# A change to a kernel

A Trainium2 kernel in Tile. Each change is traced through the code before it is run; then its result is given, and at the end why.

## The inputs

From the reference program:

~~~python
kernel_name = 'mk_adj_resnorm_d2_adj_128_bdc0b7'
~~~

The reference program's inputs, by name, type and shape:

~~~text
x: float32 [32, 512, 128]
adj: float32 [512, 512]
L0_gnn_weight_1: float32 [128, 128, 7]
L1_gnn_w3_w: float32 [128, 256]
L1_gnn_w3_b: float32 [128]
L1_gnn_u3_w: float32 [128, 128]
L1_gnn_u3_b: float32 [128]
L1_gnn_w4_w: float32 [128, 256]
L1_gnn_w4_b: float32 [128]
L1_gnn_w5_w: float32 [128, 256]
L1_gnn_w5_b: float32 [128]
L1_gnn_u5_w: float32 [128, 128]
L1_gnn_u5_b: float32 [128]
~~~

## The kernel

This version passes the check below.

~~~python
from contextlib import ExitStack
import concourse.bass as bass
import concourse.tile as tile
from concourse import mybir
from concourse.masks import make_identity
from concourse._compat import with_exitstack
F32 = mybir.dt.float32
AF = mybir.ActivationFunctionType
ALU = mybir.AluOpType
PSUM = bass.MemoryType.PSUM
P = 128
NK = 4
N = NK * P
GB = 4
STEPS = 5
EPS = 1e-5
@with_exitstack
def gnn_resnorm_kernel(
    ctx: ExitStack,
    tc: tile.TileContext,
    x: bass.AP,
    adjT: bass.AP,
    w0: bass.AP,
    w3: bass.AP,
    w4: bass.AP,
    w5: bass.AP,
    u3: bass.AP,
    u5: bass.AP,
    b3: bass.AP,
    b4: bass.AP,
    b5: bass.AP,
    ub3: bass.AP,
    ub5: bass.AP,
    out: bass.AP,
):
    nc = tc.nc
    B = x.shape[0]
    NG = B // GB
    const = ctx.enter_context(tc.tile_pool(name="const", bufs=1))
    grp = ctx.enter_context(tc.tile_pool(name="grp", bufs=2))
    work = ctx.enter_context(tc.tile_pool(name="work", bufs=4))
    small = ctx.enter_context(tc.tile_pool(name="small", bufs=4))
    psum = ctx.enter_context(tc.tile_pool(name="psum", bufs=8, space=PSUM))
    def bank(name):
        return psum.tile([P, N], F32, tag="bank", name=name)
    def load_x(g):
        xg = grp.tile([P, GB, NK, P], F32, tag="xg", name=f"xg_{g}", bufs=1)
        for b in range(GB):
            nc.sync.dma_start(
                xg[:, b, :, :], x[g * GB + b].rearrange("(p k) c -> p k c", k=NK)
            )
        return xg
    x_first = load_x(0)
    ident = const.tile([P, P], F32, tag="ident", name="ident")
    make_identity(nc, ident)
    mhalf = const.tile([P, GB * NK], F32, tag="mhalf", name="mhalf")
    nc.vector.memset(mhalf, -0.5)
    w_raw = const.tile([P, P, 7], F32, tag="w_raw", name="w_raw")
    nc.scalar.dma_start(w_raw.rearrange("p o k -> p (o k)"), w0)
    wc = const.tile([P, NK, P], F32, tag="wc", name="wc")
    nc.vector.tensor_tensor(wc[:, 0, :], w_raw[:, :, 0], ident, ALU.add)
    for j in range(1, 4):
        nc.vector.tensor_tensor(wc[:, j, :], w_raw[:, :, j], w_raw[:, :, j + 3], ALU.add)
    at = const.tile([P, NK, N], F32, tag="at", name="at")
    nc.scalar.dma_start(at, adjT)
    an = grp.tile([P, NK, N], F32, tag="v", name="an")
    at2 = const.tile([P, NK, N], F32, tag="at2", name="at2")
    for km in range(NK):
        ptr = bank(f"ptr_a_{km}")
        for k in range(NK):
            nc.tensor.transpose(
                ptr[:, k * P : (k + 1) * P], at[:, k, km * P : (km + 1) * P], ident
            )
        nc.scalar.copy(an[:, km, :], ptr)
    for k in range(NK):
        pq = bank(f"pq_{k}")
        for km in range(NK):
            nc.tensor.matmul(
                pq,
                lhsT=an[:, km, k * P : (k + 1) * P],
                rhs=at[:, km, :],
                start=(km == 0),
                stop=(km == NK - 1),
            )
        nc.vector.tensor_copy(at2[:, k, :], pq)
    H = NK // 2
    B11, B12 = at[:, :H, : N // 2], at[:, :H, N // 2 :]
    B21, B22 = at[:, H:, : N // 2], at[:, H:, N // 2 :]
    T = const.tile([P, 4, H, N // 2], F32, tag="T", name="T")
    nc.vector.tensor_tensor(T[:, 0], B12, B11, ALU.subtract)
    nc.vector.tensor_tensor(T[:, 1], B22, T[:, 0], ALU.subtract)
    nc.vector.tensor_tensor(T[:, 2], B22, B12, ALU.subtract)
    nc.vector.tensor_tensor(T[:, 3], B21, T[:, 1], ALU.subtract)
    def gate_weight(src, name):
        halves = const.tile([P, 2, P], F32, tag=f"{name}_raw", name=f"{name}_raw")
        nc.scalar.dma_start(halves, src.rearrange("(h c) o -> c h o", c=P))
        w = const.tile([P, P], F32, tag=name, name=name)
        nc.vector.tensor_tensor(w, halves[:, 0, :], halves[:, 1, :], ALU.add)
        return w
    def plain(src, name):
        t = const.tile(list(src.shape), F32, tag=name, name=name)
        nc.scalar.dma_start(t, src)
        return t
    w3s, w4s, w5s = (gate_weight(s, n) for s, n in ((w3, "w3s"), (w4, "w4s"), (w5, "w5s")))
    u3s, u5s = plain(u3, "u3s"), plain(u5, "u5s")
    b3s, b4s, b5s = plain(b3, "b3s"), plain(b4, "b4s"), plain(b5, "b5s")
    ub3s, ub5s = plain(ub3, "ub3s"), plain(ub5, "ub5s")
    hv_b = const.tile([P, 1], F32, tag="hv_b", name="hv_b")
    nc.vector.tensor_tensor(hv_b, b5s, ub5s, ALU.add)
    def rstd_of(mv, n, name):
        ve = small.tile([P, n], F32, tag=f"ve{n}", name=f"ve_{name}")
        nc.vector.tensor_scalar(ve, mv[:, :, 1], EPS, None, ALU.add)
        rstd = small.tile([P, n], F32, tag=f"rstd{n}", name=f"rstd_{name}")
        nc.gpsimd.tensor_tensor(rstd, ve, mhalf[:, :n], ALU.pow)
        return rstd
    def moments(dst, src, name):
        st = small.tile([P, 6], F32, tag="st", name=f"st_{name}", bufs=8)
        nc.vector.bn_stats(st, src)
        nc.vector.bn_aggr(dst, st)
    def normalise(dst, src, mean, rstd):
        nc.vector.tensor_scalar(dst, src, mean, rstd, ALU.subtract, ALU.mult)
    def transposed(src_of, name):
        ptr = bank(f"ptr_{name}")
        for k in range(NK):
            nc.tensor.transpose(ptr[:, k * P : (k + 1) * P], src_of(k), ident)
        return ptr
    def adj_product(X, name, tag="mT", bufs=6):
        X11, X12, X21, X22 = X[:, 0, :H], X[:, 0, H:], X[:, 1, :H], X[:, 1, H:]
        S = work.tile([P, 4, H, P], F32, tag="S", name=f"S_{name}", bufs=3)
        nc.gpsimd.tensor_tensor(S[:, 0], X21, X22, ALU.add)
        nc.gpsimd.tensor_tensor(S[:, 1], S[:, 0], X11, ALU.subtract)
        nc.gpsimd.tensor_tensor(S[:, 2], X11, X21, ALU.subtract)
        nc.gpsimd.tensor_tensor(S[:, 3], X12, S[:, 1], ALU.subtract)
        HN = N // 2
        m0 = work.tile([P, N], F32, tag=tag, name=f"m0_{name}", bufs=bufs)
        m1 = work.tile([P, N], F32, tag=tag, name=f"m1_{name}", bufs=bufs)
        Q = work.tile([P, 3, HN], F32, tag="Q", name=f"Q_{name}", bufs=2)
        pa, pb, pc = (bank(f"p{i}_{name}")[:, :HN] for i in "abc")
        def product(dst, left, right, first, last):
            for k in range(H):
                nc.tensor.matmul(
                    dst,
                    lhsT=left[:, k, :],
                    rhs=right[:, k, :],
                    start=(first and k == 0),
                    stop=(last and k == H - 1),
                    skip_group_check=True,
                )
        product(pa, X11, B11, True, False)
        nc.scalar.copy(Q[:, 0], pa)
        product(pb, X12, B21, True, True)
        product(pa, S[:, 1], T[:, 1], False, False)
        nc.vector.tensor_tensor(m0[:, :HN], pb, Q[:, 0], ALU.add)
        nc.scalar.copy(Q[:, 1], pa)
        product(pc, S[:, 0], T[:, 0], True, False)
        product(pa, S[:, 2], T[:, 2], False, False)
        nc.scalar.copy(Q[:, 2], pa)
        nc.vector.tensor_tensor(m1[:, HN:], pc, Q[:, 2], ALU.add)
        product(pa, X22, T[:, 3], False, True)
        nc.scalar.copy(m1[:, :HN], pa)
        product(pc, S[:, 3], B22, False, True)
        nc.vector.tensor_tensor(m0[:, HN:], pc, Q[:, 1], ALU.add)
        return m0, m1
    def last_norm(g, b, h):
        nm = f"1_{g}_{b}"
        mv1 = small.tile([P, NK, 2], F32, tag="mv1", name=f"mv1_{nm}")
        for k in range(NK):
            moments(mv1[:, k, :], h[:, k, :], f"{nm}_{k}")
        rstd1 = rstd_of(mv1, NK, nm)
        y = work.tile([P, NK, P], F32, tag="y", name=f"y_{nm}", bufs=3)
        for k in range(NK):
            normalise(y[:, k, :], h[:, k, :], mv1[:, k, 0:1], rstd1[:, k : k + 1])
        nc.sync.dma_start(out[g * GB + b].rearrange("(p k) c -> p k c", k=NK), y)
    def layer0(g, xg, done):
        xTs, tTs = [], []
        U = grp.tile([P, NK, GB, P], F32, tag="U", name=f"U_{g}", bufs=1)
        for b in range(GB):
            if b % 2 == 0:
                tTs.extend(adj_product(xg[:, b : b + 2], f"x_{g}_{b}", "tT", 4))
                yield
            ptr = transposed(lambda k: xg[:, b, k, :], f"x_{g}_{b}")
            xT = work.tile([P, N], F32, tag="xT", name=f"xT_{g}_{b}", bufs=4)
            nc.scalar.copy(xT, ptr)
            xTs.append(xT)
            pq = bank(f"pq_{g}_{b}")
            for k in range(NK):
                c = slice(k * P, (k + 1) * P)
                nc.tensor.matmul(pq[:, c], lhsT=xT[:, c], rhs=wc[:, 2, :], start=True, stop=False)
                nc.tensor.matmul(pq[:, c], lhsT=tTs[b][:, c], rhs=wc[:, 3, :], start=False, stop=True)
            nc.vector.tensor_copy(U[:, :, b, :], pq.rearrange("p (k o) -> p k o", k=NK))
            yield
        v = grp.tile([P, NK, GB * P], F32, tag="v", name=f"v_{g}")
        mv = small.tile([P, NK * GB, 2], F32, tag="mv0", name=f"mv0_{g}")
        for ko in range(NK):
            c = slice(ko * P, (ko + 1) * P)
            py = bank(f"py_{g}_{ko}")
            for k in range(NK):
                nc.tensor.matmul(
                    py,
                    lhsT=at2[:, k, c],
                    rhs=U[:, k, :, :].rearrange("p b o -> p (b o)"),
                    start=(k == 0),
                    stop=False,
                )
            for b in range(GB):
                dst = py[:, b * P : (b + 1) * P]
                nc.tensor.matmul(dst, lhsT=xTs[b][:, c], rhs=wc[:, 0, :], start=False, stop=False)
                nc.tensor.matmul(
                    dst, lhsT=tTs[b][:, c], rhs=wc[:, 1, :], start=False, stop=(b == GB - 1)
                )
            nc.scalar.copy(v[:, ko, :], py)
            for b in range(GB):
                moments(mv[:, ko * GB + b, :], v[:, ko, b * P : (b + 1) * P], f"{g}_{ko}_{b}")
            yield
        h0 = grp.tile([P, GB, NK, P], F32, tag="h0", name=f"h0_{g}")
        rstd = rstd_of(mv, NK * GB, f"0_{g}")
        hT = []
        for b in range(GB):
            for k in range(NK):
                i = k * GB + b
                normalise(
                    h0[:, b, k, :], v[:, k, b * P : (b + 1) * P], mv[:, i, 0:1], rstd[:, i : i + 1]
                )
            ptr = transposed(lambda k: h0[:, b, k, :], f"h0_{g}_{b}")
            t = work.tile([P, N], F32, tag="hT0", name=f"hT_{g}_{b}_init", bufs=5)
            nc.scalar.copy(t, ptr)
            hT.append(t)
            yield
        done.append((h0, hT))
    def layer1(g, h0, hT):
        h = [h0[:, b : b + 2] for b in range(0, GB, 2)]
        for s in range(STEPS):
            for b in range(GB):
                nm = f"{g}_{s}_{b}"
                if b % 2 == 0:
                    m = adj_product(h[b // 2], f"h_{nm}")
                    if s < STEPS - 1:
                        h[b // 2] = work.tile([P, 2, NK, P], F32, tag="h", name=f"h_{nm}", bufs=4)
                    yield
                mT = m[b % 2]
                pu = bank(f"pu_{nm}")
                nc.tensor.matmul(pu, lhsT=u3s, rhs=hT[b], start=True, stop=True)
                uT = work.tile([P, N], F32, tag="uT", name=f"uT_{nm}", bufs=3)
                nc.scalar.activation(uT, pu, AF.Identity, bias=ub3s)
                pr = bank(f"pr_{nm}")
                nc.tensor.matmul(pr, lhsT=w4s, rhs=mT, start=True, stop=True)
                nc.vector.scalar_tensor_tensor(pr, pr, b4s, uT, ALU.add, ALU.add)
                nc.scalar.activation(pr, pr, AF.Sigmoid)
                rh = work.tile([P, N], F32, tag="rh", name=f"rh_{nm}", bufs=3)
                nc.vector.tensor_tensor(rh, pr, hT[b], ALU.mult)
                pz = bank(f"pz_{nm}")
                nc.tensor.matmul(pz, lhsT=w3s, rhs=mT, start=True, stop=True)
                nc.vector.scalar_tensor_tensor(pz, pz, b3s, uT, ALU.add, ALU.add)
                z = work.tile([P, N], F32, tag="z", name=f"z_{nm}")
                nc.scalar.activation(z, pz, AF.Sigmoid)
                ph = bank(f"ph_{nm}")
                nc.tensor.matmul(ph, lhsT=w5s, rhs=mT, start=True, stop=False)
                nc.tensor.matmul(ph, lhsT=u5s, rhs=rh, start=False, stop=True)
                nc.scalar.activation(ph, ph, AF.Tanh, bias=hv_b)
                nc.vector.tensor_tensor(ph, ph, hT[b], ALU.subtract)
                nc.vector.tensor_tensor(ph, ph, z, ALU.mult)
                hT_new = work.tile([P, N], F32, tag="hT", name=f"hT_{nm}", bufs=8)
                nc.vector.tensor_tensor(hT_new, ph, hT[b], ALU.add)
                hT[b] = hT_new
                ptr = transposed(lambda k: hT_new[:, k * P : (k + 1) * P], f"h_{nm}")
                if s < STEPS - 1:
                    nc.scalar.copy(h[b // 2][:, b % 2].rearrange("p k c -> p (k c)"), ptr)
                else:
                    hf = work.tile([P, NK, P], F32, tag="hf", name=f"hf_{nm}", bufs=2)
                    nc.vector.tensor_tensor(
                        hf.rearrange("p k c -> p (k c)"),
                        ptr,
                        h0[:, b].rearrange("p k c -> p (k c)"),
                        ALU.add,
                    )
                    last_norm(g, b, hf)
                yield
    done = []
    for _ in layer0(0, x_first, done):
        pass
    for g in range(NG):
        ahead = layer0(g + 1, load_x(g + 1), done) if g + 1 < NG else iter(())
        for i, _ in enumerate(layer1(g, *done[g])):
            if i % 2 == 1 or i > 20:
                next(ahead, None)
        for _ in ahead:
            pass
def kernel(
    x,
    adj,
    L0_gnn_weight_1,
    L1_gnn_w3_w,
    L1_gnn_w3_b,
    L1_gnn_u3_w,
    L1_gnn_u3_b,
    L1_gnn_w4_w,
    L1_gnn_w4_b,
    L1_gnn_w5_w,
    L1_gnn_w5_b,
    L1_gnn_u5_w,
    L1_gnn_u5_b,
):
    import numpy as np
    import concourse.bacc as bacc
    from concourse.bass_utils import run_bass_kernel_spmd
    x = np.asarray(x)
    adjT = np.asarray(adj).reshape(P, NK, P, NK).transpose(2, 3, 1, 0).reshape(P, NK, N)
    ins = [
        ("x", x),
        ("adjT", adjT),
        ("w0", np.asarray(L0_gnn_weight_1).reshape(P, P * 7)),
        ("w3", np.asarray(L1_gnn_w3_w).T),
        ("w4", np.asarray(L1_gnn_w4_w).T),
        ("w5", np.asarray(L1_gnn_w5_w).T),
        ("u3", np.asarray(L1_gnn_u3_w).T),
        ("u5", np.asarray(L1_gnn_u5_w).T),
        ("b3", np.asarray(L1_gnn_w3_b).reshape(P, 1)),
        ("b4", np.asarray(L1_gnn_w4_b).reshape(P, 1)),
        ("b5", np.asarray(L1_gnn_w5_b).reshape(P, 1)),
        ("ub3", np.asarray(L1_gnn_u3_b).reshape(P, 1)),
        ("ub5", np.asarray(L1_gnn_u5_b).reshape(P, 1)),
    ]
    nc = bacc.Bacc("TRN2", target_bir_lowering=False, num_devices=1)
    arrays, args = {}, []
    for name, a in ins:
        a = np.ascontiguousarray(a)
        arrays[f"in_{name}"] = a
        args.append(
            nc.dram_tensor(f"in_{name}", a.shape, mybir.dt.from_np(a.dtype), kind="ExternalInput").ap()
        )
    args.append(nc.dram_tensor("out_0", x.shape, F32, kind="ExternalOutput").ap())
    with tile.TileContext(nc) as tc:
        gnn_resnorm_kernel(tc, *args)
    r = run_bass_kernel_spmd(nc, [arrays], core_ids=[0])
    return r.results[0]["out_0"]
~~~

## The check

Each version is built for the chip and then run in the instruction-level simulator with its race detector on. The run must end, and the outputs must be finite and agree with the reference within bounds. A version can fail by a data race, a semaphore race, a deadlock, NaN or inf, wrong values, a read of memory that it has not written, or a refusal by the build. The simulator fills memory that was never written with NaN and refuses most reads of bytes that still belong to an earlier tile. Tile gives a tile its slot at its first write; tiles of one tag take their slots in the order in which the code first writes them, while other ready work may be reordered; a deadlock over slots is found when the kernel is built.

## Change 1, to the kernel above

~~~diff
--- before.py
+++ after.py
@@ -11,9 +11,30 @@
 P = 128
 NK = 4
 N = NK * P
-GB = 4
+H = NK // 2
+HN = N // 2
+WINDOW = 4
 STEPS = 5
 EPS = 1e-5
+class Order:
+    def __init__(self):
+        self.now = 0.0
+        self.tasks = []
+        self.count = 0
+    def add(self, task, ready=0.0):
+        self.tasks.append([ready, self.count, task])
+        self.count += 1
+    def run(self):
+        while self.tasks:
+            first = min(self.tasks, key=lambda t: (max(t[0], self.now), t[1]))
+            self.now = max(self.now, first[0])
+            try:
+                cost, wait = next(first[2])
+            except StopIteration:
+                self.tasks.remove(first)
+                continue
+            self.now += cost
+            first[0] = self.now + wait
 @with_exitstack
 def gnn_resnorm_kernel(
     ctx: ExitStack,
@@ -34,79 +55,79 @@
     out: bass.AP,
 ):
     nc = tc.nc
-    B = x.shape[0]
-    NG = B // GB
+    NP = x.shape[0] // 2
     const = ctx.enter_context(tc.tile_pool(name="const", bufs=1))
-    grp = ctx.enter_context(tc.tile_pool(name="grp", bufs=2))
     work = ctx.enter_context(tc.tile_pool(name="work", bufs=4))
     small = ctx.enter_context(tc.tile_pool(name="small", bufs=4))
     psum = ctx.enter_context(tc.tile_pool(name="psum", bufs=8, space=PSUM))
+    order = Order()
     def bank(name):
         return psum.tile([P, N], F32, tag="bank", name=name)
-    def load_x(g):
-        xg = grp.tile([P, GB, NK, P], F32, tag="xg", name=f"xg_{g}", bufs=1)
-        for b in range(GB):
-            nc.sync.dma_start(
-                xg[:, b, :, :], x[g * GB + b].rearrange("(p k) c -> p k c", k=NK)
-            )
+    def sb(tag, name, bufs, shape=(P, N)):
+        return work.tile(list(shape), F32, tag=tag, name=f"{tag}_{name}", bufs=bufs)
+    def load_x(q):
+        xg = sb("xg", q, 2, (P, 2, NK, P))
+        for b in range(2):
+            nc.sync.dma_start(xg[:, b], x[2 * q + b].rearrange("(p k) c -> p k c", k=NK))
         return xg
     x_first = load_x(0)
+    at = const.tile([P, NK, N], F32, tag="at", name="at")
+    for k in range(NK):
+        nc.sync.dma_start(at[:, k], adjT[:, k])
     ident = const.tile([P, P], F32, tag="ident", name="ident")
     make_identity(nc, ident)
-    mhalf = const.tile([P, GB * NK], F32, tag="mhalf", name="mhalf")
+    mhalf = const.tile([P, 2 * NK], F32, tag="mhalf", name="mhalf")
     nc.vector.memset(mhalf, -0.5)
-    w_raw = const.tile([P, P, 7], F32, tag="w_raw", name="w_raw")
-    nc.scalar.dma_start(w_raw.rearrange("p o k -> p (o k)"), w0)
+    w_raw = sb("raw", "w0", 1, (P, P, 7))
+    nc.sync.dma_start(w_raw.rearrange("p o k -> p (o k)"), w0)
     wc = const.tile([P, NK, P], F32, tag="wc", name="wc")
     nc.vector.tensor_tensor(wc[:, 0, :], w_raw[:, :, 0], ident, ALU.add)
     for j in range(1, 4):
         nc.vector.tensor_tensor(wc[:, j, :], w_raw[:, :, j], w_raw[:, :, j + 3], ALU.add)
-    at = const.tile([P, NK, N], F32, tag="at", name="at")
-    nc.scalar.dma_start(at, adjT)
-    an = grp.tile([P, NK, N], F32, tag="v", name="an")
-    at2 = const.tile([P, NK, N], F32, tag="at2", name="at2")
-    for km in range(NK):
-        ptr = bank(f"ptr_a_{km}")
-        for k in range(NK):
-            nc.tensor.transpose(
-                ptr[:, k * P : (k + 1) * P], at[:, k, km * P : (km + 1) * P], ident
-            )
-        nc.scalar.copy(an[:, km, :], ptr)
-    for k in range(NK):
-        pq = bank(f"pq_{k}")
-        for km in range(NK):
-            nc.tensor.matmul(
-                pq,
-                lhsT=an[:, km, k * P : (k + 1) * P],
-                rhs=at[:, km, :],
-                start=(km == 0),
-                stop=(km == NK - 1),
-            )
-        nc.vector.tensor_copy(at2[:, k, :], pq)
-    H = NK // 2
-    B11, B12 = at[:, :H, : N // 2], at[:, :H, N // 2 :]
-    B21, B22 = at[:, H:, : N // 2], at[:, H:, N // 2 :]
-    T = const.tile([P, 4, H, N // 2], F32, tag="T", name="T")
-    nc.vector.tensor_tensor(T[:, 0], B12, B11, ALU.subtract)
-    nc.vector.tensor_tensor(T[:, 1], B22, T[:, 0], ALU.subtract)
-    nc.vector.tensor_tensor(T[:, 2], B22, B12, ALU.subtract)
-    nc.vector.tensor_tensor(T[:, 3], B21, T[:, 1], ALU.subtract)
     def gate_weight(src, name):
-        halves = const.tile([P, 2, P], F32, tag=f"{name}_raw", name=f"{name}_raw")
-        nc.scalar.dma_start(halves, src.rearrange("(h c) o -> c h o", c=P))
+        halves = sb("half", name, 3, (P, 2, P))
+        nc.sync.dma_start(halves, src.rearrange("(h c) o -> c h o", c=P))
         w = const.tile([P, P], F32, tag=name, name=name)
         nc.vector.tensor_tensor(w, halves[:, 0, :], halves[:, 1, :], ALU.add)
         return w
     def plain(src, name):
         t = const.tile(list(src.shape), F32, tag=name, name=name)
-        nc.scalar.dma_start(t, src)
+        nc.sync.dma_start(t, src)
         return t
+    B11, B12 = at[:, :H, :HN], at[:, :H, HN:]
+    B21, B22 = at[:, H:, :HN], at[:, H:, HN:]
+    T = const.tile([P, 4, H, HN], F32, tag="T", name="T")
+    nc.vector.tensor_tensor(T[:, 0], B12, B11, ALU.subtract)
+    nc.vector.tensor_tensor(T[:, 1], B22, T[:, 0], ALU.subtract)
+    nc.vector.tensor_tensor(T[:, 2], B22, B12, ALU.subtract)
+    nc.vector.tensor_tensor(T[:, 3], B21, T[:, 1], ALU.subtract)
     w3s, w4s, w5s = (gate_weight(s, n) for s, n in ((w3, "w3s"), (w4, "w4s"), (w5, "w5s")))
     u3s, u5s = plain(u3, "u3s"), plain(u5, "u5s")
     b3s, b4s, b5s = plain(b3, "b3s"), plain(b4, "b4s"), plain(b5, "b5s")
     ub3s, ub5s = plain(ub3, "ub3s"), plain(ub5, "ub5s")
     hv_b = const.tile([P, 1], F32, tag="hv_b", name="hv_b")
     nc.vector.tensor_tensor(hv_b, b5s, ub5s, ALU.add)
+    at2 = const.tile([P, NK, N], F32, tag="at2", name="at2")
+    squared = []
+    def square():
+        an = sb("an", "", 1, (P, NK, N))
+        for km in range(NK):
+            ptr = transposed(lambda k: at[:, k, km * P : (km + 1) * P], f"a_{km}")
+            nc.scalar.copy(an[:, km, :], ptr)
+            yield 0.44, 0.0 if km < NK - 1 else 1.0
+        for k in range(NK):
+            pq = bank(f"sq_{k}")
+            for km in range(NK):
+                nc.tensor.matmul(
+                    pq,
+                    lhsT=an[:, km, k * P : (k + 1) * P],
+                    rhs=at[:, km, :],
+                    start=(km == 0),
+                    stop=(km == NK - 1),
+                )
+            nc.vector.tensor_copy(at2[:, k, :], pq)
+            yield 3.44, 0.0 if k < NK - 1 else 1.0
+        squared.append(True)
     def rstd_of(mv, n, name):
         ve = small.tile([P, n], F32, tag=f"ve{n}", name=f"ve_{name}")
         nc.vector.tensor_scalar(ve, mv[:, :, 1], EPS, None, ALU.add)
@@ -124,17 +145,20 @@
         for k in range(NK):
             nc.tensor.transpose(ptr[:, k * P : (k + 1) * P], src_of(k), ident)
         return ptr
-    def adj_product(X, name, tag="mT", bufs=6):
+    def chunk(k):
+        return slice(k * P, (k + 1) * P)
+    def block_sums(X, name):
         X11, X12, X21, X22 = X[:, 0, :H], X[:, 0, H:], X[:, 1, :H], X[:, 1, H:]
-        S = work.tile([P, 4, H, P], F32, tag="S", name=f"S_{name}", bufs=3)
+        S = sb("S", name, 3, (P, 4, H, P))
         nc.gpsimd.tensor_tensor(S[:, 0], X21, X22, ALU.add)
         nc.gpsimd.tensor_tensor(S[:, 1], S[:, 0], X11, ALU.subtract)
         nc.gpsimd.tensor_tensor(S[:, 2], X11, X21, ALU.subtract)
         nc.gpsimd.tensor_tensor(S[:, 3], X12, S[:, 1], ALU.subtract)
-        HN = N // 2
-        m0 = work.tile([P, N], F32, tag=tag, name=f"m0_{name}", bufs=bufs)
-        m1 = work.tile([P, N], F32, tag=tag, name=f"m1_{name}", bufs=bufs)
-        Q = work.tile([P, 3, HN], F32, tag="Q", name=f"Q_{name}", bufs=2)
+        return S
+    def adj_product(X, name, m, fill):
+        X11, X12, X22 = X[:, 0, :H], X[:, 0, H:], X[:, 1, H:]
+        S = block_sums(X, name)
+        Q = sb("Q", name, 3, (P, 3, HN))
         pa, pb, pc = (bank(f"p{i}_{name}")[:, :HN] for i in "abc")
         def product(dst, left, right, first, last):
             for k in range(H):
@@ -148,143 +172,167 @@
                 )
         product(pa, X11, B11, True, False)
         nc.scalar.copy(Q[:, 0], pa)
+        yield 0.86, 0.0
         product(pb, X12, B21, True, True)
+        nc.vector.tensor_tensor(m[0][:, :HN], pb, Q[:, 0], ALU.add)
+        yield 0.86, 0.2
         product(pa, S[:, 1], T[:, 1], False, False)
-        nc.vector.tensor_tensor(m0[:, :HN], pb, Q[:, 0], ALU.add)
         nc.scalar.copy(Q[:, 1], pa)
+        yield 0.86, 0.0
         product(pc, S[:, 0], T[:, 0], True, False)
+        yield 0.86, 0.0
+        yield next(fill), 0.0
         product(pa, S[:, 2], T[:, 2], False, False)
         nc.scalar.copy(Q[:, 2], pa)
-        nc.vector.tensor_tensor(m1[:, HN:], pc, Q[:, 2], ALU.add)
+        nc.vector.tensor_tensor(m[1][:, HN:], pc, Q[:, 2], ALU.add)
+        yield 0.86, 0.0
+        yield next(fill), 0.5
         product(pa, X22, T[:, 3], False, True)
-        nc.scalar.copy(m1[:, :HN], pa)
+        nc.scalar.copy(m[1][:, :HN], pa)
+        yield 0.86, 0.6
         product(pc, S[:, 3], B22, False, True)
-        nc.vector.tensor_tensor(m0[:, HN:], pc, Q[:, 1], ALU.add)
-        return m0, m1
-    def last_norm(g, b, h):
-        nm = f"1_{g}_{b}"
-        mv1 = small.tile([P, NK, 2], F32, tag="mv1", name=f"mv1_{nm}")
+        nc.vector.tensor_tensor(m[0][:, HN:], pc, Q[:, 1], ALU.add)
+        yield 0.86, 0.0
+    def last_norm(i, h):
+        mv1 = small.tile([P, NK, 2], F32, tag="mv1", name=f"mv1_{i}")
         for k in range(NK):
-            moments(mv1[:, k, :], h[:, k, :], f"{nm}_{k}")
-        rstd1 = rstd_of(mv1, NK, nm)
-        y = work.tile([P, NK, P], F32, tag="y", name=f"y_{nm}", bufs=3)
+            moments(mv1[:, k, :], h[:, k, :], f"{i}_{k}")
+        rstd1 = rstd_of(mv1, NK, f"1_{i}")
+        y = sb("y", i, 2, (P, NK, P))
         for k in range(NK):
             normalise(y[:, k, :], h[:, k, :], mv1[:, k, 0:1], rstd1[:, k : k + 1])
-        nc.sync.dma_start(out[g * GB + b].rearrange("(p k) c -> p k c", k=NK), y)
-    def layer0(g, xg, done):
-        xTs, tTs = [], []
-        U = grp.tile([P, NK, GB, P], F32, tag="U", name=f"U_{g}", bufs=1)
-        for b in range(GB):
-            if b % 2 == 0:
-                tTs.extend(adj_product(xg[:, b : b + 2], f"x_{g}_{b}", "tT", 4))
-                yield
-            ptr = transposed(lambda k: xg[:, b, k, :], f"x_{g}_{b}")
-            xT = work.tile([P, N], F32, tag="xT", name=f"xT_{g}_{b}", bufs=4)
-            nc.scalar.copy(xT, ptr)
-            xTs.append(xT)
-            pq = bank(f"pq_{g}_{b}")
+        nc.sync.dma_start(out[i].rearrange("(p k) c -> p k c", k=NK), y)
+    def pair(q, xg):
+        nm = f"x{q}"
+        tT = [sb("tT", f"{q}_{b}", 4) for b in range(2)]
+        xT = []
+        def x_transposes():
+            for b in range(2):
+                ptr = transposed(lambda k: xg[:, b, k, :], f"{nm}_{b}")
+                xT.append(sb("xT", f"{q}_{b}", 4))
+                nc.scalar.copy(xT[b], ptr)
+                yield 0.44
+        yield from adj_product(xg, nm, tT, x_transposes())
+        yield 0.0, 1.2
+        U = sb("U", q, 2, (P, NK, 2, P))
+        for b in (1, 0):
+            pq = bank(f"pq_{q}_{b}")
             for k in range(NK):
-                c = slice(k * P, (k + 1) * P)
-                nc.tensor.matmul(pq[:, c], lhsT=xT[:, c], rhs=wc[:, 2, :], start=True, stop=False)
-                nc.tensor.matmul(pq[:, c], lhsT=tTs[b][:, c], rhs=wc[:, 3, :], start=False, stop=True)
+                dst = pq[:, chunk(k)]
+                nc.tensor.matmul(dst, lhsT=xT[b][:, chunk(k)], rhs=wc[:, 2, :], start=True, stop=False)
+                nc.tensor.matmul(dst, lhsT=tT[b][:, chunk(k)], rhs=wc[:, 3, :], start=False, stop=True)
             nc.vector.tensor_copy(U[:, :, b, :], pq.rearrange("p (k o) -> p k o", k=NK))
-            yield
-        v = grp.tile([P, NK, GB * P], F32, tag="v", name=f"v_{g}")
-        mv = small.tile([P, NK * GB, 2], F32, tag="mv0", name=f"mv0_{g}")
-        for ko in range(NK):
-            c = slice(ko * P, (ko + 1) * P)
-            py = bank(f"py_{g}_{ko}")
-            for k in range(NK):
-                nc.tensor.matmul(
-                    py,
-                    lhsT=at2[:, k, c],
-                    rhs=U[:, k, :, :].rearrange("p b o -> p (b o)"),
-                    start=(k == 0),
-                    stop=False,
-                )
-            for b in range(GB):
-                dst = py[:, b * P : (b + 1) * P]
-                nc.tensor.matmul(dst, lhsT=xTs[b][:, c], rhs=wc[:, 0, :], start=False, stop=False)
-                nc.tensor.matmul(
-                    dst, lhsT=tTs[b][:, c], rhs=wc[:, 1, :], start=False, stop=(b == GB - 1)
-                )
-            nc.scalar.copy(v[:, ko, :], py)
-            for b in range(GB):
-                moments(mv[:, ko * GB + b, :], v[:, ko, b * P : (b + 1) * P], f"{g}_{ko}_{b}")
-            yield
-        h0 = grp.tile([P, GB, NK, P], F32, tag="h0", name=f"h0_{g}")
-        rstd = rstd_of(mv, NK * GB, f"0_{g}")
+            yield 1.76, 0.0
+        yield 0.0, 1.2
+        while not squared:
+            yield 0.0, 0.5
+        h0 = sb("h0", q, 5, (P, 2, NK, P))
+        for half in range(2):
+            py = bank(f"py_{q}_{half}").rearrange("p (k b o) -> p k b o", k=H, b=2)
+            v = sb("v", f"{q}_{half}", 3, (P, H, 2, P))
+            for j in range(H):
+                ko = half * H + j
+                for k in range(NK):
+                    nc.tensor.matmul(
+                        py[:, j].rearrange("p b o -> p (b o)"),
+                        lhsT=at2[:, k, chunk(ko)],
+                        rhs=U[:, k].rearrange("p b o -> p (b o)"),
+                        start=(k == 0),
+                        stop=False,
+                    )
+                for b in range(2):
+                    for w, src in ((0, xT), (1, tT)):
+                        nc.tensor.matmul(
+                            py[:, j, b],
+                            lhsT=src[b][:, chunk(ko)],
+                            rhs=wc[:, w, :],
+                            start=False,
+                            stop=(b == 1 and w == 1),
+                        )
+                yield 2.6, 0.0
+            nc.scalar.copy(v, py)
+            mv = small.tile([P, H * 2, 2], F32, tag="mv0", name=f"mv0_{q}_{half}")
+            for j in range(H):
+                for b in range(2):
+                    moments(mv[:, j * 2 + b, :], v[:, j, b], f"0_{q}_{half}_{j}_{b}")
+            rstd = rstd_of(mv, H * 2, f"0_{q}_{half}")
+            for j in range(H):
+                for b in range(2):
+                    i = j * 2 + b
+                    normalise(h0[:, b, half * H + j], v[:, j, b], mv[:, i, 0:1], rstd[:, i : i + 1])
+        yield 0.0, 7.0
         hT = []
-        for b in range(GB):
-            for k in range(NK):
-                i = k * GB + b
-                normalise(
-                    h0[:, b, k, :], v[:, k, b * P : (b + 1) * P], mv[:, i, 0:1], rstd[:, i : i + 1]
-                )
-            ptr = transposed(lambda k: h0[:, b, k, :], f"h0_{g}_{b}")
-            t = work.tile([P, N], F32, tag="hT0", name=f"hT_{g}_{b}_init", bufs=5)
-            nc.scalar.copy(t, ptr)
-            hT.append(t)
-            yield
-        done.append((h0, hT))
-    def layer1(g, h0, hT):
-        h = [h0[:, b : b + 2] for b in range(0, GB, 2)]
+        for b in range(2):
+            ptr = transposed(lambda k: h0[:, b, k, :], f"h0_{q}_{b}")
+            hT.append(sb("hT", f"{q}_{b}", 11))
+            nc.scalar.copy(hT[b], ptr)
+            yield 0.44, 0.0
+        X = h0
         for s in range(STEPS):
-            for b in range(GB):
-                nm = f"{g}_{s}_{b}"
-                if b % 2 == 0:
-                    m = adj_product(h[b // 2], f"h_{nm}")
-                    if s < STEPS - 1:
-                        h[b // 2] = work.tile([P, 2, NK, P], F32, tag="h", name=f"h_{nm}", bufs=4)
-                    yield
-                mT = m[b % 2]
-                pu = bank(f"pu_{nm}")
-                nc.tensor.matmul(pu, lhsT=u3s, rhs=hT[b], start=True, stop=True)
-                uT = work.tile([P, N], F32, tag="uT", name=f"uT_{nm}", bufs=3)
-                nc.scalar.activation(uT, pu, AF.Identity, bias=ub3s)
-                pr = bank(f"pr_{nm}")
-                nc.tensor.matmul(pr, lhsT=w4s, rhs=mT, start=True, stop=True)
-                nc.vector.scalar_tensor_tensor(pr, pr, b4s, uT, ALU.add, ALU.add)
-                nc.scalar.activation(pr, pr, AF.Sigmoid)
-                rh = work.tile([P, N], F32, tag="rh", name=f"rh_{nm}", bufs=3)
-                nc.vector.tensor_tensor(rh, pr, hT[b], ALU.mult)
-                pz = bank(f"pz_{nm}")
-                nc.tensor.matmul(pz, lhsT=w3s, rhs=mT, start=True, stop=True)
-                nc.vector.scalar_tensor_tensor(pz, pz, b3s, uT, ALU.add, ALU.add)
-                z = work.tile([P, N], F32, tag="z", name=f"z_{nm}")
-                nc.scalar.activation(z, pz, AF.Sigmoid)
-                ph = bank(f"ph_{nm}")
-                nc.tensor.matmul(ph, lhsT=w5s, rhs=mT, start=True, stop=False)
-                nc.tensor.matmul(ph, lhsT=u5s, rhs=rh, start=False, stop=True)
-                nc.scalar.activation(ph, ph, AF.Tanh, bias=hv_b)
-                nc.vector.tensor_tensor(ph, ph, hT[b], ALU.subtract)
-                nc.vector.tensor_tensor(ph, ph, z, ALU.mult)
-                hT_new = work.tile([P, N], F32, tag="hT", name=f"hT_{nm}", bufs=8)
-                nc.vector.tensor_tensor(hT_new, ph, hT[b], ALU.add)
-                hT[b] = hT_new
-                ptr = transposed(lambda k: hT_new[:, k * P : (k + 1) * P], f"h_{nm}")
-                if s < STEPS - 1:
-                    nc.scalar.copy(h[b // 2][:, b % 2].rearrange("p k c -> p (k c)"), ptr)
-                else:
-                    hf = work.tile([P, NK, P], F32, tag="hf", name=f"hf_{nm}", bufs=2)
-                    nc.vector.tensor_tensor(
-                        hf.rearrange("p k c -> p (k c)"),
-                        ptr,
-                        h0[:, b].rearrange("p k c -> p (k c)"),
-                        ALU.add,
-                    )
-                    last_norm(g, b, hf)
-                yield
-    done = []
-    for _ in layer0(0, x_first, done):
-        pass
-    for g in range(NG):
-        ahead = layer0(g + 1, load_x(g + 1), done) if g + 1 < NG else iter(())
-        for i, _ in enumerate(layer1(g, *done[g])):
-            if i % 2 == 1 or i > 20:
-                next(ahead, None)
-        for _ in ahead:
-            pass
+            m = [sb("m", f"{q}_{s}_{b}", 6) for b in range(2)]
+            uT = {}
+            def u_products():
+                for b in (1, 0):
+                    pu = bank(f"pu_{q}_{s}_{b}")
+                    nc.tensor.matmul(pu, lhsT=u3s, rhs=hT[b], start=True, stop=True)
+                    uT[b] = sb("uT", f"{q}_{s}_{b}", 5)
+                    nc.scalar.activation(uT[b], pu, AF.Identity, bias=ub3s)
+                    yield 0.86
+            yield from adj_product(X, f"{q}_{s}", m, u_products())
+            X_new = sb("h", f"{q}_{s}", 4, (P, 2, NK, P)) if s < STEPS - 1 else None
+            left = []
+            for b in (1, 0):
+                order.add(gates(q, s, b, m[b], uT[b], hT, X_new, h0, left), order.now + 1.2)
+            while len(left) < 2:
+                yield 0.0, 0.5
+            yield 0.0, max(0.0, max(left) - order.now)
+            X = X_new
+    def gates(q, s, b, mT, uT, hT, X_new, h0, left):
+        nm = f"{q}_{s}_{b}"
+        h = hT[b]
+        pr = bank(f"pr_{nm}")
+        nc.tensor.matmul(pr, lhsT=w4s, rhs=mT, start=True, stop=True)
+        nc.vector.scalar_tensor_tensor(pr, pr, b4s, uT, ALU.add, ALU.add)
+        nc.scalar.activation(pr, pr, AF.Sigmoid)
+        rh = sb("rh", nm, 4)
+        nc.vector.tensor_tensor(rh, pr, h, ALU.mult)
+        yield 0.86, 0.0
+        pz = bank(f"pz_{nm}")
+        nc.tensor.matmul(pz, lhsT=w3s, rhs=mT, start=True, stop=True)
+        nc.vector.scalar_tensor_tensor(pz, pz, b3s, uT, ALU.add, ALU.add)
+        z = sb("z", nm, 4)
+        nc.scalar.activation(z, pz, AF.Sigmoid)
+        yield 0.86, 0.0
+        ph = bank(f"ph_{nm}")
+        nc.tensor.matmul(ph, lhsT=w5s, rhs=mT, start=True, stop=False)
+        yield 0.86, 2.5
+        nc.tensor.matmul(ph, lhsT=u5s, rhs=rh, start=False, stop=True)
+        nc.scalar.activation(ph, ph, AF.Tanh, bias=hv_b)
+        nc.vector.tensor_tensor(ph, ph, h, ALU.subtract)
+        nc.vector.tensor_tensor(ph, ph, z, ALU.mult)
+        h_new = sb("hT", nm, 11)
+        nc.vector.tensor_tensor(h_new, ph, h, ALU.add)
+        hT[b] = h_new
+        yield 0.86, 5.0
+        ptr = transposed(lambda k: h_new[:, chunk(k)], f"h_{nm}")
+        if X_new is not None:
+            nc.scalar.copy(X_new[:, b].rearrange("p k c -> p (k c)"), ptr)
+        else:
+            hf = sb("hf", nm, 2, (P, NK, P))
+            nc.vector.tensor_tensor(
+                hf.rearrange("p k c -> p (k c)"), ptr, h0[:, b].rearrange("p k c -> p (k c)"), ALU.add
+            )
+            last_norm(2 * q + b, hf)
+        left.append(order.now + 0.44 + 1.5)
+        yield 0.44, 0.0
+    def pairs(first):
+        for q in range(first, NP, WINDOW):
+            yield from pair(q, x_first if q == 0 else load_x(q))
+    for first in range(WINDOW):
+        order.add(pairs(first), first * 2.0)
+        if first == 0:
+            order.add(square(), 7.0)
+    order.run()
 def kernel(
     x,
     adj,
~~~

### Trace

1. Hunks in order.
   - Constants: `GB` goes; `H`, `HN`, `WINDOW` and a build-time `Order` arrive.
   - Pools: `grp` goes; `sb` makes tags in `work` (`xg`, `raw`, `half`, `an` and others). Loads move to the sync queue; `adjT` loads in four slices; `mhalf` shrinks to 8 columns.
   - `square()` becomes a generator writing `at2`.
   - `adj_product` becomes a generator taking `m` and `fill`; `Q` goes from 2 to 3 buffers.
   - `last_norm` indexes `out[i]`.
   - `layer0` and `layer1` become `pair` and `gates`. `U`, `v`, `h0`, `py` are per pair; `hT`, `uT`, `m` have 11, 5 and 6 buffers.
   - The driver starts four `pairs` generators and `square()`.

2. SBUF bytes per partition.
   - const: at, T, at2 3×8192 = 24576; wc 2048; ident 512; w3s, w4s, w5s 1536; u3s, u5s 1024; mhalf 32; six vectors padded to 32 give 192. Sum 29920.
   - work: xg 8192, raw 3584, half 3072, an 8192, S 12288, Q 9216, tT 8192, xT 8192, U 8192, h0 20480, v 6144, hT 22528, m 12288, uT 10240, h 16384, rh 8192, z 8192, hf 4096, y 4096. Sum 181760.
   - small: st 256, ve4, rstd4, mv0, mv1 128 each. Sum 768.
   - Total 212448. The Trainium skill's SBUF page gives 224 KiB less 16 KiB of DMA scratch, about 208 KiB, or 212992. This fits with a few hundred bytes left; the margin is thin because the page says "≈".

3. Is anything read before its writer? `tT` is `m` for layer 0. `adj_product` writes `m[0][:, :HN]`, `m[1][:, HN:]`, `m[1][:, :HN]` and `m[0][:, HN:]`, so both tiles are whole. `next(fill)` runs twice, and both fill generators yield twice, so both `xT` and both `uT` exist on return. The copy precedes each fill yield.

4. Can `at2` be read too early? The first reader, `lhsT=at2[:, k, chunk(ko)]`, is built after `while not squared`, and `squared.append(True)` follows the last `tensor_copy(at2[:, k, :], pq)`. Program order therefore holds write before read, and Tile tracks the dependency.

5. Strassen values. `m0` left is `pb + Q0`. `Q1` is `pa` after S1·T1, `Q2` after S2·T2. `m1` right is `pc + Q2` while `pc` holds only S0·T0; S3·B22 is then added and `m0` right is `pc + Q1`. That is the earlier algebra; the yields keep this order.

6. PSUM bits in `py`. One bank holds j=0 and j=1, each 256 columns. The `start` at j=1, k=0 clears the whole bank's bits, which the Trainium skill's PSUM page says clears no data. The j=0 sums have ended by then, since all their matmuls are built earlier on the same tile. Within j=1 the 256 columns are written at k=0, so the narrower `start=False` matmuls accumulate. `pq` closes each 128-column chunk before the next start. In `pa`, the only start is the first product; the bank belongs to that tile until its last copy.

7. Shapes. `v` is [128,2,2,128] and `py` rearranges 512 into 2×2×128. `mv0` has four entries, `mhalf[:, :4]` matches, and `i = j * 2 + b` agrees in moments and normalise. The GpSimd instructions read only SBUF. The `hf` add and the `m` adds each take one PSUM input.

8. Order at the start, run by hand. P0 has count 0, square 1, P1 2, P2 3, P3 4; a tie goes to the lowest count. P0 runs to 5.38, P1 writes its `pa` to 6.24, P0 goes on, square takes its transposes from 7.10. P0 writes U0 to 14.10, square's products run to 27.86 with P0 polling between. P1 advances, `squared` is set near 29.6, and P0 runs all of `py` to 41.28.

9. Could P2 and P3 exhaust `tT`, `xT` and `U` before P0 frees them? P2's first instruction comes at about 41.3, after P0's last `py` matmul. So four `tT`, four `xT` and two `U` are not held against a waiting P0.

10. Steady state, `m` with 6 slots and four pairs. P0, P1, P2 in gates hold six; the fourth pair's `m[0]` waits. Meanwhile that pair can hold `pa`, `pb`, `pc` and two `pu`, five banks. With `uT` at 5, the third pair may hold one `pu` too: six. Two banks remain for P0's gates. `pr` and `pz` finish on their own, `ph` needs `rh` and `z`, so gates proceed one after another, freeing `uT` after `pz` and `m` after `ph`. Slots come free.

11. Could four products be open together? A stalled pair past its `pc` can close `pa` and `pc` without a new bank, because `pu` is separate. A jam needs three pairs before `pc` while a fourth with higher priority runs through, with `Q` and `S` at 3. The lower three would have to start in reverse priority within about 2.6 of each other. Gates are served oldest first, so pairs normally return in their own order. Not excluded by a full simulation, but nothing in the hand-run trips leads there.

12. Other tags. `hT`: 8 current plus one new is 9, under 11. `h0`: one per pair, 4, under 5. `h`: `X` is fully read in `adj_product` before `gates` writes `X_new`, so 4. `rh` and `z` end with the second `ph` half; a wait there leaves earlier gates free to finish. `xg` at 2 makes a load wait for the older pair's product only. In `gates`, `h = hT[b]` is taken before `hT[b] = h_new`, and the next step waits for both entries of `left`.

13. Python details. `transposed` and `gates` are bound before `order.run()`. Lambdas are consumed at once. Tasks added inside `next` do not disturb `first`, and unique counts make `remove` exact. With `NP` pairs, `out[2 * q + b]` covers every batch entry.

14. Weighing. No definite fault emerged. The riskiest places are bank and slot pressure among four interleaved pairs, and the few hundred spare bytes. The riskiest new read, `at2` inside `pair`, is closed by `while not squared`. The forecast is a pass, with a slot deadlock as the main remaining risk.

Verdict before the run: it passes the check (chance of passing: 80 in 100).

### Result

The version passed the check. It also gave the right result on a Trainium2 chip.

## Why change 1 passed

A near version read memory that it had not written, or went out of bounds:

~~~text
RuntimeError: Attempt to read data for sbuf tensor at2_122 (id: 27) accessed memory that's uninitialized
~~~

From that version to this one:

~~~diff
--- before.py
+++ after.py
@@ -109,4 +109,5 @@
     nc.vector.tensor_tensor(hv_b, b5s, ub5s, ALU.add)
     at2 = const.tile([P, NK, N], F32, tag="at2", name="at2")
+    squared = []
     def square():
         an = sb("an", "", 1, (P, NK, N))
@@ -126,5 +127,6 @@
                 )
             nc.vector.tensor_copy(at2[:, k, :], pq)
-            yield 3.44, 0.0
+            yield 3.44, 0.0 if k < NK - 1 else 1.0
+        squared.append(True)
     def rstd_of(mv, n, name):
         ve = small.tile([P, n], F32, tag=f"ve{n}", name=f"ve_{name}")
@@ -223,4 +225,6 @@
             yield 1.76, 0.0
         yield 0.0, 1.2
+        while not squared:
+            yield 0.0, 0.5
         h0 = sb("h0", q, 5, (P, 2, NK, P))
         for half in range(2):
~~~

The easiest place to break is `at2`. It is filled by the task `square()` and read by `lhsT=at2[:, k, chunk(ko)]` in `pair`. `Order` picks tasks by estimated time, so only the built order decides which comes first. Tile derives dependencies from instructions already traced, and a read traced before its write has no writer to wait for.

Running the printed costs by hand, the first pair finishes `U` at 14.10 and is ready again at 15.30. The first product step of `square()` then ends at 17.54, with `at2[:, 0]` written. In the near version the first pair wins the tie at 17.54 by its lower count, and its `py` loop reads `at2[:, k, chunk(ko)]` for k up to 3. That matches "sbuf tensor at2_122 ... accessed memory that's uninitialized". The message names the tensor, not the instruction, but this line is the only reader of `at2` in the code.

In the passing version `while not squared` makes the pair yield until `squared.append(True)`, which follows the copy for k = 3. By hand that falls at 29.58, and the pair leaves the loop at 30.88. The deciding rule, that a writer must be traced before its reader, comes from the code and Tile's access tracking; the message shows the consequence.

The trace in hindsight. The forecast was right. Step 4 decided it, and step 8 ran the timing: 14.10, 27.86, near 29.6 and 41.28 all recompute, as does the 212448-byte total in step 2.

Step 9 is false in "P2's first instruction comes at about 41.3": the second pair takes its second fill from 41.28 to 41.72 first, so the third pair starts at 41.72. Its conclusion stands.

Steps 10 and 11 rested on estimates, and step 11 said the jam was "Not excluded by a full simulation". The result settles that no slot deadlock occurs in this build, and that the thin SBUF margin is enough.

To carry over. When a setup computation becomes a task interleaved with its consumers by estimated times, check that each consumer is held by an explicit flag set after the last write, because a tie or an estimate can place the read first in the built order.
